# A change to a kernel

A Trainium2 kernel in raw Bass for eight cores. Each change is traced through the code before it is run; then its result is given, and at the end why.

## The inputs

From the reference program:

~~~python
kernel_name = 'mk_sandwich_d1_jaxref_4096_0e8119'
def setup_inputs(seed: int = 0):
    np.random.seed(seed)
    _w = jnp.asarray
    def _L0_attn_setup():
        import jax, jax.numpy as jnp
        import numpy as np
        from jax import lax
        BLOCK_LEN = 128
        NEG_INF = -1000000000.0
        key = jax.random.key(seed)
        ks = jax.random.split(key, 8)
        N, L, Dm = (2, 8192, 4096)
        W, H, dh = (1024, 16, 64)
        s = lambda fan: 1.0 / np.sqrt(fan)
        return {'inputs': jax.random.normal(ks[0], (N, L, Dm), jnp.float32), 'conv_w': jax.random.normal(ks[1], (3, Dm, 3 * W), jnp.float32) * s(3 * Dm), 'conv_b': jnp.zeros((3 * W,), jnp.float32), 'wq': jax.random.normal(ks[2], (W, H, dh), jnp.float32) * s(W), 'bq': jnp.zeros((H, dh), jnp.float32), 'wk': jax.random.normal(ks[3], (W, H, dh), jnp.float32) * s(W), 'bk': jnp.zeros((H, dh), jnp.float32), 'wv': jax.random.normal(ks[4], (W, H, dh), jnp.float32) * s(W), 'bv': jnp.zeros((H, dh), jnp.float32), 'wo': jax.random.normal(ks[5], (H, dh, W), jnp.float32) * s(H * dh), 'bo': jnp.zeros((W,), jnp.float32), 'proj_w': jax.random.normal(ks[6], (W, Dm), jnp.float32) * s(W), 'proj_b': jnp.zeros((Dm,), jnp.float32)}
    _L0_attn_in = _L0_attn_setup()
    def _L0_ffn_setup():
        import jax, jax.numpy as jnp
        import numpy as np
        HID, INT, LAT, NE, K = (4096, 8192, 2048, 8, 2)
        LN_EPS = 1e-05
        def _layernorm(x, gamma, beta):
            mu = jnp.mean(x, axis=-1, keepdims=True)
            var = jnp.var(x, axis=-1, keepdims=True)
            return (x - mu) * jax.lax.rsqrt(var + LN_EPS) * gamma + beta
        key = jax.random.key(seed)
        ks = jax.random.split(key, 8)
        s = lambda d: 1.0 / np.sqrt(d)
        return {'hidden_states': jax.random.normal(ks[0], (4, 2048, HID), jnp.float32), 'gate_w': jax.random.normal(ks[1], (HID, NE), jnp.float32) * s(HID), 'up_w': jax.random.normal(ks[2], (HID, INT), jnp.float32) * s(HID), 'down_w': jax.random.normal(ks[3], (INT, HID), jnp.float32) * s(INT), 'fc1_w': jax.random.normal(ks[4], (HID, LAT), jnp.float32) * s(HID), 'fc2_w': jax.random.normal(ks[5], (LAT, HID), jnp.float32) * s(LAT), 'expert_w': jax.random.normal(ks[6], (LAT, LAT), jnp.float32), 'ln_gamma': jnp.ones((HID,), jnp.float32), 'ln_beta': jnp.zeros((HID,), jnp.float32)}
    _L0_ffn_in = _L0_ffn_setup()
    _d = {
        "L0_attn_inputs": _L0_attn_in["inputs"],
        "L0_attn_conv_w": _L0_attn_in["conv_w"],
        "L0_attn_conv_b": _L0_attn_in["conv_b"],
        "L0_attn_wq": _L0_attn_in["wq"],
        "L0_attn_bq": _L0_attn_in["bq"],
        "L0_attn_wk": _L0_attn_in["wk"],
        "L0_attn_bk": _L0_attn_in["bk"],
        "L0_attn_wv": _L0_attn_in["wv"],
        "L0_attn_bv": _L0_attn_in["bv"],
        "L0_attn_wo": _L0_attn_in["wo"],
        "L0_attn_bo": _L0_attn_in["bo"],
        "L0_attn_proj_w": _L0_attn_in["proj_w"],
        "L0_attn_proj_b": _L0_attn_in["proj_b"],
        "L0_ffn_gate_w": _L0_ffn_in["gate_w"],
        "L0_ffn_up_w": _L0_ffn_in["up_w"],
        "L0_ffn_down_w": _L0_ffn_in["down_w"],
        "L0_ffn_fc1_w": _L0_ffn_in["fc1_w"],
        "L0_ffn_fc2_w": _L0_ffn_in["fc2_w"],
        "L0_ffn_expert_w": _L0_ffn_in["expert_w"],
        "L0_ffn_ln_gamma": _L0_ffn_in["ln_gamma"],
        "L0_ffn_ln_beta": _L0_ffn_in["ln_beta"],
    }
    _x0 = _d["L0_attn_inputs"]
    _d["L0_attn_inputs"] = jax.random.normal(jax.random.fold_in(jax.random.key(seed), 1), (2, 4096, 4096), dtype=_x0.dtype)
    del _x0
    return _d
~~~

## The kernel

This version passes the check below. Parts that the changes do not touch are left out, as marked.

~~~python
import numpy as np
import concourse.bass as bass
import concourse.mybir as mybir
from concourse.bass_utils import run_bass_kernel_spmd
F32 = mybir.dt.float32
BF16 = mybir.dt.bfloat16
U8 = mybir.dt.uint8
AF = mybir.ActivationFunctionType
ALU = mybir.AluOpType
AX = mybir.AxisListType
T = 1024
NT = 8
D = 4096
DC = 32
W3C = 24
WDC = 8
HD = 16
PAIRS = 8
INTC = 64
LATC = 16
NE = 8
EPS = 1e-5
NEG = -1e9
POOL_B = 220928
CO_ID_BF = 0
CO_ID_F32 = 256
CO_MASK = 768
CO_ONES_BF = 1024
CO_STAGE = 1280
CO_ONES_F32 = 1792
# ... lines 31 to 46 stand in the diff
R_QT = 118528
R_KT = 134912
R_O = (151296, 200448)
R_WO = 159488
R_ATTNW = 175872
# ... lines 52 to 86 left out
E_EXP = 32
# ... lines 88 to 91 left out
GF = 7
GU = 32
# ... lines 94 to 107 left out
def fill_units():
    v = [("v", b, hv, "D") for b in range(NT) for hv in range(2)]
    out = [("k", p, 0, "A") for p in range(PAIRS)] + [("q", p, 0, "A") for p in range(PAIRS)]
    out += v[0:8]
    out += [("k", p, 1, "A") for p in range(PAIRS)] + [("q", p, 1, "A") for p in range(PAIRS)]
    out += v[8:16]
    out += [("o", m, 0, "A") for m in range(WDC)] + [("o", m, 1, "A") for m in range(WDC)]
    return out
UNITS = fill_units()
STEP_UNITS = (4, 4, 4, 3, 3, 3, 3, 3, 3, 2, 2, 2, 1, 1, 1, 1)
STEP_FIRST = tuple(16 + sum(STEP_UNITS[:i]) for i in range(NHB + 1))
def done_by(eng, n):
    return sum(1 for x in UNITS[:n] if x[3] == eng)
def unit_at(what, chunk, half):
# ... lines 122 to 130 stand in the diff
    "pj", "pea", "pev", "lx0", "lx1", "sq1", "mv1", "r1", "x2r", "sq2", "mv2", "r2", "t2r",
    "tg", "tga", "tgv", "sp0", "sp1",
    "gwl", "ggm", "gtop", "gdg", "gbm", "gbv",
    "m1", "e1", "fh", "mx", "exv", "st0", "st1", "st2", "st3", "moel",
    "ws0", "ws1", "ws2", "ws3", "ws4", "ws5", "sm", "sw", "scp", "dq", "eu", "hc", "hd", "hl",
    "gbl", "dg", "md", "du", "da", "ds", "cva", "cra", "cvb", "crb", "cok",
    "x2a", "x2b", "x2c", "x2d", "xb", "ffa", "fin", "oa", "ob", "oc", "od",
    "tb", "tw", "tp", "to",
)
class Tally:
    def __init__(self):
        self.v = 0
# ... lines 143 to 153 stand in the diff
    dwv = nc.dram_tensor("wv", [WDC, 128, 1024], F32, kind="ExternalInput").ap()
    dwo = nc.dram_tensor("wo", [PAIRS, 128, 1024], F32, kind="ExternalInput").ap()
    dproj = nc.dram_tensor("projw", [8, 128, D], F32, kind="ExternalInput").ap()
    dgate = nc.dram_tensor("gater", [128, DC, NE], F32, kind="ExternalInput").ap()
    dup = nc.dram_tensor("upw", [INTC, 128, DC, 128], F32, kind="ExternalInput").ap()
    ddown = nc.dram_tensor("downw", [FB, NGR, 128, 2048], F32, kind="ExternalInput").ap()
    dfc1 = nc.dram_tensor("fc1w", [LATC, 128, DC, 128], F32, kind="ExternalInput").ap()
    dexp = nc.dram_tensor("expw", [LATC, 128, LATC, 128], F32, kind="ExternalInput").ap()
    dconvb = nc.dram_tensor("convb", [128, W3C], F32, kind="ExternalInput").ap()
    dbq = nc.dram_tensor("bq", [128, PAIRS], F32, kind="ExternalInput").ap()
    dbk = nc.dram_tensor("bk", [128, PAIRS], F32, kind="ExternalInput").ap()
    dbv = nc.dram_tensor("bv", [1, 1024], F32, kind="ExternalInput").ap()
    dbo = nc.dram_tensor("bo", [128, PAIRS], F32, kind="ExternalInput").ap()
    dprojb = nc.dram_tensor("projb", [128, DC], F32, kind="ExternalInput").ap()
    dgam = nc.dram_tensor("gamma", [1, D], F32, kind="ExternalInput").ap()
    dbet = nc.dram_tensor("beta", [1, D], F32, kind="ExternalInput").ap()
    didb = nc.dram_tensor("id_bf", [128, 128], BF16, kind="ExternalInput").ap()
    didf = nc.dram_tensor("id_f32", [128, 128], F32, kind="ExternalInput").ap()
    dmask = nc.dram_tensor("mask", [128, 128], BF16, kind="ExternalInput").ap()
# ... lines 173 to 177 left out
    def bF(off, cols, parts=128):
        return pool[0:parts, off : off + cols * 4].bitcast(F32)
    def bB(off, cols, parts=128):
        return pool[0:parts, off : off + cols * 2].bitcast(BF16)
    ps8 = nc.alloc_psum_tensor("ps8", [128, 4096], F32).ap()
    ps8b = ps8.bitcast(BF16)
    pbf = [ps8[:, i * 512 : (i + 1) * 512] for i in range(8)]
    pbb = [ps8b[:, i * 1024 : (i + 1) * 1024] for i in range(8)]
    id_bf = bB(CO_ID_BF, 128)
    id_f32 = bF(CO_ID_F32, 128)
    mask = bB(CO_MASK, 128)
# ... lines 189 to 191 left out
    ones_f32 = bF(CO_ONES_F32, 128)
    convbT = bF(CO_STAGE, W3C)
    boT = bF(CO_STAGE + 96, PAIRS)
    bqT = bF(CO_STAGE + 128, PAIRS)
    bkT = bF(CO_STAGE + 160, PAIRS)
    pbT = bF(CO_STAGE + 192, DC)
    pbh = bB(CO_STAGE + 320, DC)
    pbl = bB(CO_STAGE + 384, DC)
    gate_sb = bB(CO_STAGE, DC * NE)
    bv_row = bF(R_BV, 1024, parts=1)
    bvh = bB(R_BV + 4096, 1024, parts=1)
    bvl = bB(R_BV + 6144, 1024, parts=1)
    stats = bF(CO_STATS, 128)
# ... lines 205 to 223 stand in the diff
    wo_sb = bB(R_WO, PAIRS * 1024)
    vh_sb = bB(R_VH, NT * 1024)
    qT = bB(R_QT, PAIRS * 1024)
    kT = bB(R_KT, PAIRS * 1024)
    o_fm = [bB(o, PAIRS * 512) for o in R_O]
    attnW = [bB(R_ATTNW + i * 8192, PAIRS * 512) for i in range(2)]
    proj_sb = [bB(R_PROJ + f * 8192, WDC * 512) for f in range(8)]
# ... lines 231 to 233 left out
    xt = [bF(o, D) for o in R_X]
# ... lines 235 to 265 left out
    cw = [sem[f"cw{s}"] for s in range(N_CONVSL)]
# ... lines 267 to 272 left out
    def slot_free(eng, g):
        if g < E_PAIR:
            eng.wait_ge(sem["m1"], 3 + g // 2)
        elif E_EXP <= g < E_UP:
            eng.wait_ge(sem["mx"], 2 * (g - E_EXP) + 2)
        elif g < E_DOWN:
# ... lines 279 to 283 left out
        else:
            f, gr = (g - E_DOWN) // NGR, (g - E_DOWN) % NGR
            if gr < NGR - 1:
                eng.wait_ge(sem["dg"], f * (NGR - 1) + gr + 1)
# ... lines 288 to 310 stand in the diff
        sy.wait_ge(sem["fm"], len(UNITS))
        sy.dma_start(xt[1], dx[128:256]).then_inc(sem["lx1"], 16)
        for t in range(NT):
            sy.wait_ge(sem["x2r"], t + 1)
            sy.dma_start(dx2sp[t], xt[t % 2]).then_inc(sem[f"sp{t % 2}"], 16)
            if t < NT - 2:
                sy.wait_ge(sem["t2r"], t + 1)
                sy.wait_ge(sem[f"sp{t % 2}"], 16 * (t // 2 + 1))
                sy.dma_start(xt[t % 2], dx[(t + 2) * 128 : (t + 3) * 128]).then_inc(sem[f"lx{t % 2}"], 16)
# ... lines 320 to 356 left out
            sy.dma_start(dout[(4 + t) * 128 : (5 + t) * 128, pc * 2048 : (pc + 1) * 2048],
                         x2f[t][:, pc * 2048 : (pc + 1) * 2048]).then_inc(outd[t], 16)
        sy.wait_ge(outd[0], 64)
        sy.wait_ge(outd[1], 64)
# ... lines 361 to 383 stand in the diff
        po.wait_ge(sem["om"], NHB)
        for f in range(6, 8):
            po.dma_start(proj_sb[f], dproj[f]).then_inc(sem[f"pw{f}"], 16)
        po.wait_ge(sem["fm"], len(UNITS))
        po.wait_ge(sem["fa"], done_by("A", len(UNITS)))
        po.wait_ge(sem["pbr"], 32)
        po.dma_start(gate_sb, dgate.rearrange("p a b -> p (a b)")).then_inc(sem["gwl"], 16)
        for g in range(E_DOWN):
            if g == 3:
                po.wait_ge(sem["pj"], 64)
            if g == 5:
                po.wait_ge(sem["tg"], 32)
            if PREV[g] is not None:
                slot_free(po, PREV[g])
            dst = wslot[slot_of(g)].rearrange("p (a b) -> p a b", a=16)
            if g < E_PAIR:
                src = dfc1[g // 2][:, (g % 2) * 16 : (g % 2) * 16 + 16, :]
            elif g < E_EXP:
                j, (top, kh) = (g - E_PAIR) // 4, ((1, 1), (1, 0), (0, 0), (0, 1))[g % 4]
                src = dfc1[2 + j + GF * top][:, kh * 16 : kh * 16 + 16, :]
            elif g < E_UP:
                src = dexp[g - E_EXP]
            else:
                j, (top, kh) = (g - E_UP) // 4, ((1, 1), (1, 0), (0, 0), (0, 1))[g % 4]
                src = dup[j + GU * top][:, kh * 16 : kh * 16 + 16, :]
            po.dma_start(dst, src).then_inc(ws[slot_of(g)], 16)
        for g in range(E_DOWN, E_END):
            slot_free(po, PREV[g])
            f, gr = (g - E_DOWN) // NGR, (g - E_DOWN) % NGR
            po.dma_start(wslot[slot_of(g)], ddown[f % FB, gr]).then_inc(ws[slot_of(g)], 16)
            if g == E_DOWN + 4:
                po.dma_start(gb_g, dgam.broadcast_to([128, D])).then_inc(sem["gbl"], 16)
                po.dma_start(gb_b, dbet.broadcast_to([128, D])).then_inc(sem["gbl"], 16)
        for c in range(8):
            t, pc = c // 2, c % 2
            xc = x2f[t][:, pc * 2048 : (pc + 1) * 2048]
# ... lines 420 to 430 stand in the diff
            te.wait_ge(sem["fv"], done_by("D", u - 1))
        if what == "v":
            for k in range(WDC):
                te.matmul(bank, c_fm[:, (16 + k) * 1024 + c * 128 : (16 + k) * 1024 + (c + 1) * 128],
                          wv_sb[:, k * 1024 + half * 512 : k * 1024 + half * 512 + 512],
                          start=(k == 0), stop=False)
            te.matmul(bank, ones_bf, bvh[:, half * 512 : half * 512 + 512], start=False, stop=False)
            it = te.matmul(bank, ones_bf, bvl[:, half * 512 : half * 512 + 512], start=False, stop=True)
        elif what == "o":
            for k in range(PAIRS):
                it = te.matmul(bank, wo_sb[:, k * 1024 + c * 128 : k * 1024 + (c + 1) * 128],
                               o_fm[half][:, k * 512 : (k + 1) * 512], start=(k == 0), stop=(k == PAIRS - 1))
        else:
            w_sb, first = (wk_sb, 8) if what == "k" else (wq_sb, 0)
            for k in range(WDC):
                it = te.matmul(bank, w_sb[:, k * 1024 + c * 128 : k * 1024 + (c + 1) * 128],
                               c_fm[:, (first + k) * 1024 + half * 512 : (first + k) * 1024 + half * 512 + 512],
                               start=(k == 0), stop=(k == WDC - 1))
        it.then_inc(sem["fm"], 1)
    def pe_scores(te, i):
        b, par = i // 2, i % 2
# ... lines 452 to 456 left out
        for j in range(8):
# ... lines 458 to 460 left out
            c0 = par * 1024 + (j % 2) * 512 + (j // 2) * 128
            it = te.matmul(ps8[:, c0 : c0 + 128], qT[rows, cols], kT[rows, cols], start=False, stop=(j >= 6))
        it.then_inc(sem["sc"], 1)
    def pe_o_transpose(te, i):
        te.wait_ge(sem["nm"], i + 1)
        for j in range(4):
            it = te.transpose(pbb[5][:, j * 128 : (j + 1) * 128], on[i % 2][:, j * 128 : (j + 1) * 128], id_bf)
        it.then_inc(sem["ot"], 1)
    def pe_t2_group(te, t, g):
# ... lines 470 to 480 left out
        it.then_inc(sem["tg"], 1)
    def pe_gate(te, t):
        h, c0 = t // 4, (t % 4) * 128
# ... lines 484 to 488 left out
        it.then_inc(sem["ggm"], 1)
    def pe_fc1_head(te, p):
        m, h = FC1_HEAD[p]
        for kh in range(2):
# ... lines 493 to 497 left out
        it.then_inc(sem["m1"], 1)
    def pair_bank(j, i):
        return 4 + (7 * j + i) % 4
    def pe_product(te, j, i, w, x):
# ... lines 502 to 504 left out
        it.then_inc(sem["sm"], 1)
    def pe_pair(te, j):
        g = first_granule(j)
        a22, a21, a11, a12 = (wslot[slot_of(g + i)] for i in range(4))
        up = j >= GF
# ... lines 510 to 554 left out
        if up:
# ... lines 556 to 560 left out
        pe_product(te, j, 5, a21, sum6)
        te.wait_ge(sem["sw"], 5 * j + 4)
        te.wait_ge(sem["scp"], 4 * j + 3)
        if j == 0:
            te.wait_ge(sem["fh"], 5)
# ... lines 566 to 611 stand in the diff
                pe_scores(te, i + 1)
            u0, u1 = STEP_FIRST[i], STEP_FIRST[i + 1]
            mid = u0 + (u1 - u0 + 1) // 2
            if i == 10:
                te.wait_ge(sem["wo"], 16)
                te.wait_ge(sem["oe"], 8)
            for u in range(u0, mid):
                pe_unit(te, u)
# ... lines 620 to 624 left out
            for j in range(8):
                it = te.transpose(pbb[4][:, j * 128 : (j + 1) * 128], pexp[par][:, j * 128 : (j + 1) * 128], id_bf)
            it.then_inc(sem["tr"], 1)
# ... lines 628 to 630 left out
            te.wait_ge(sem["fv"], done_by("D", unit_at("v", i // 2, par) + 1))
            if i >= 1:
                te.wait_ge(sem["oe"], i)
            for j in range(8):
                c0 = (i // 2) * 1024 + (8 * par + 2 * (j % 4) + j // 4) * 64
                it = te.matmul(pbf[5][:, j * 64 : (j + 1) * 64], pts[par][:, j * 128 : (j + 1) * 128],
                               vh_sb[:, c0 : c0 + 64], start=True, stop=True)
            it.then_inc(sem["om"], 1)
# ... lines 639 to 644 left out
        for t in range(NT):
            for f in range(8):
# ... lines 647 to 656 left out
                for k in range(WDC):
                    it = te.matmul(pbf[4 + n % 4],
                                   attnW[t // 4][:, k * 512 + (t % 4) * 128 : k * 512 + (t % 4) * 128 + 128],
                                   proj_sb[f][:, k * 512 : (k + 1) * 512], start=False, stop=(k == WDC - 1))
                it.then_inc(sem["pj"], 1)
# ... lines 662 to 687 left out
        for m in range(LATC):
            g = E_EXP + m
            loaded(te, g)
            for h in range(2):
# ... lines 692 to 698 left out
                for k in range(LATC):
                    if n == 0 and k == 8:
                        te.wait_ge(sem["dq"], 8 * GF)
                    it = te.matmul(pbf[4 + (n + 1) % 4], wslot[slot_of(g)][:, k * 128 : (k + 1) * 128],
                                   lat[:, k * 1024 + h * 512 : k * 1024 + h * 512 + 512],
                                   start=(k == 0), stop=(k == LATC - 1))
                it.then_inc(sem["mx"], 1)
# ... lines 706 to 708 left out
        for f in range(16):
            ps = f // FB
            for gr in range(NGR):
# ... lines 712 to 719 left out
                for t in range(4):
                    bk = (f % 2) * 4 + t
                    if gr == 0 and f >= 2:
                        te.wait_ge(sem["da"], 4 * (f - 2) + t + 1)
                    for j in range(4):
# ... lines 725 to 729 left out
                        it = te.matmul(pbf[bk], lhs, wslot[slot_of(g)][:, j * 512 : (j + 1) * 512],
                                       start=(k == 0), stop=(k == 79))
                    if gr == NGR - 1:
                        it.then_inc(sem["md"], 1)
                if gr < NGR - 1:
# ... lines 735 to 758 stand in the diff
            se.wait_ge(sem["fm"], u + 1)
            if what == "q":
                se.activation(qT[:, c * 1024 + half * 512 : c * 1024 + half * 512 + 512], bank, AF.Identity,
                              bias=bqT[:, c : c + 1], scale=0.125).then_inc(sem["fa"], 1)
            elif what == "k":
                se.activation(kT[:, c * 1024 + half * 512 : c * 1024 + half * 512 + 512], bank, AF.Identity,
                              bias=bkT[:, c : c + 1], scale=1.0).then_inc(sem["fa"], 1)
            else:
                se.activation(attnW[half][:, c * 512 : (c + 1) * 512], bank, AF.Identity,
                              bias=boT[:, c : c + 1], scale=1.0).then_inc(sem["fa"], 1)
        def exp_heads(i, heads):
            par = i % 2
            for j in heads:
                it = se.activation(pexp[par][:, j * 128 : (j + 1) * 128],
# ... lines 773 to 779 stand in the diff
        exp_heads(0, range(8)).then_inc(sem["ex"], 1)
        for i in range(NHB):
            mine = [u for u in range(STEP_FIRST[i], STEP_FIRST[i + 1]) if UNITS[u][3] == "A"]
            if i + 1 < NHB:
                se.wait_ge(sem["mx8"], i + 2)
# ... lines 785 to 787 left out
            for q in range(4):
                if i + 1 < NHB:
                    it = exp_heads(i + 1, range(2 * q, 2 * q + 2))
                    if q == 3:
                        it.then_inc(sem["ex"], 1)
# ... lines 793 to 800 left out
        def proj_evac(t, f):
            n = t * 8 + f
            se.wait_ge(sem["pj"], n + 1)
            se.activation(at[t][:, f * 512 : (f + 1) * 512], pbf[4 + n % 4], AF.Identity,
                          accum_out=asum[t % 2][:, f : f + 1]).then_inc(sem["pea"], 1)
        def t2_evac(t, g):
            se.wait_ge(sem["tg"], 4 * t + g + 1)
            dst = t2T[t // 4].rearrange("p (k c) -> p k c", k=DC)[:, g * 8 : g * 8 + 8,
                                                                (t % 4) * 128 : (t % 4) * 128 + 128]
            se.activation(dst, pbb[g % 2].rearrange("p (a b) -> p a b", a=8), AF.Identity).then_inc(sem["tga"], 1)
        def tile_rstd(t, col, ready, done):
            st = lnst[t % 2]
            se.wait_ge(sem[ready], t + 1)
            se.activation(st[:, col + 1 : col + 2], st[:, col : col + 1], AF.Ln, bias=EPS, scale=1.0).then_inc(
                sem["ach"], 1)
            se.wait_ge(sem["ach"], ach.up())
            se.activation(st[:, col + 1 : col + 2], st[:, col + 1 : col + 2], AF.Exp, bias=0.0,
                          scale=-0.5).then_inc(sem[done], 1)
        for t in range(NT + 2):
            v, w = t - 1, t - 2
            if 0 <= v < NT:
                se.wait_ge(sem["pev"], 5 * v + 5)
                se.wait_ge(sem["pea"], 3 * v + 3)
                src = at[v] if v < 4 else at[v].rearrange("p (k c) -> p k c", k=DC)
                se.activation(junk_sq(v), src, AF.Square, accum_out=lnst[v % 2][:, 0:1]).then_inc(sem["sq1"], 1)
# ... lines 826 to 836 left out
            if 0 <= v < NT:
                se.wait_ge(sem["x2r"], v + 1)
                se.activation(at[v], xt[v % 2], AF.Square, accum_out=lnst[v % 2][:, 8:9]).then_inc(sem["sq2"], 1)
                tile_rstd(v, 10, "mv2", "r2")
        def copy_out(j, i, dst):
            se.wait_ge(sem["sm"], 7 * j + i + 1)
            se.activation(dst, pbf[pair_bank(j, i)], AF.Identity).then_inc(sem["scp"], 1)
        def square_relu(j, i, dst):
            bank = pbf[pair_bank(j, i)]
            se.activation(bank, bank, AF.Relu).then_inc(sem["ach"], 1)
            se.wait_ge(sem["ach"], ach.up())
            se.activation(dst, bank, AF.Square).then_inc(sem["eu"], 1)
        se.wait_ge(sem["t2r"], NT)
# ... lines 850 to 876 left out
        def evac_stats(f):
            ps, fb = f // FB, f % FB
            for t in range(4):
                bk = (f % 2) * 4 + t
                se.wait_ge(sem["du"], 4 * f + t + 1)
                se.activation(pbf[bk], pbf[bk], AF.Identity, accum_out=part[:, 0, t, fb : fb + 1]).then_inc(
                    sem["ach"], 1)
                se.wait_ge(sem["ach"], ach.up())
                se.activation(pbf[bk], pbf[bk], AF.Square, accum_out=part[:, 1, t, fb : fb + 1]).then_inc(
                    sem["ach"], 1)
                se.wait_ge(sem["ach"], ach.up())
                se.activation(pbf[bk], ut[ps][t][:, fb * 512 : (fb + 1) * 512], AF.Square,
                              accum_out=part[:, 3, t, fb : fb + 1]).then_inc(sem["da"], 1)
        def coef_rstd(ps):
            se.wait_ge(sem["cva"], ps + 1)
            se.activation(cf[2], cf[1], AF.Ln, bias=EPS, scale=1.0).then_inc(sem["ach"], 1)
            se.wait_ge(sem["ach"], ach.up())
            se.activation(cf[2], cf[2], AF.Exp, bias=0.0, scale=-0.5).then_inc(sem["cra"], 1)
            se.wait_ge(sem["cvb"], ps + 1)
            se.activation(cf[4], cf[3], AF.Ln, bias=EPS, scale=1.0).then_inc(sem["ach"], 1)
            se.wait_ge(sem["ach"], ach.up())
            se.activation(cf[4], cf[4], AF.Exp, bias=0.0, scale=-0.5).then_inc(sem["crb"], 1)
# ... lines 899 to 901 left out
        for f in range(8, 16):
            if f < 12:
# ... lines 904 to 906 left out
                se.activation(x2f[t % 2], x2f[t % 2], AF.Identity, bias=cf[7][:, t : t + 1], scale=1.0).then_inc(
# ... lines 908 to 911 left out
        for c in range(8):
            t, pc = c // 2, c % 2
            if c >= 2:
                se.wait_ge(sem["tp"], c - 1)
            se.activation(wtail[c % 2], gb_g[:, pc * 2048 : (pc + 1) * 2048], AF.Identity,
# ... lines 917 to 964 stand in the diff
            ve.tensor_copy(vh_sb[:, b * 1024 + hv * 512 : b * 1024 + hv * 512 + 512],
                           pbf[6 + u % 2]).then_inc(sem["fv"], 1)
        def row_max(i):
            par = i % 2
            ve.wait_ge(sem["sc"], i + 1)
            ve.reduce_max(negm[par], ps8[:, par * 1024 : par * 1024 + 1024].rearrange("p (h c) -> p h c", h=8),
                          axis=AX.X, negate=True).then_inc(sem["mx8"], 1)
        def o_evac(i):
            b, hf = i // 2, i // 8
            ve.wait_ge(sem["ot"], i + 1)
            dst = o_fm[hf].rearrange("p (k c) -> p k c", k=PAIRS)
            ve.tensor_copy(dst[:, 4 * (i % 2) : 4 * (i % 2) + 4, (b % 4) * 128 : (b % 4) * 128 + 128],
                           pbb[5].rearrange("p (a c) -> p a c", a=8)[:, 0:4]).then_inc(sem["oe"], 1)
        row_max(0)
        for i in range(NHB):
            par = i % 2
# ... lines 981 to 992 left out
            ve.tensor_copy(pts[par], pbb[4]).then_inc(sem["pt"], 1)
# ... lines 994 to 997 left out
            ve.reciprocal(linv[par], lsum[par]).then_inc(sem["rl"], 1)
            ve.wait_ge(sem["rl"], i + 1)
            ve.wait_ge(sem["om"], i + 1)
            ve.tensor_tensor(on[par].rearrange("p (h e) -> p h e", h=8),
                             pbf[5].rearrange("p (h e) -> p h e", h=8),
                             linv[par].unsqueeze(2).broadcast_to([128, 8, 64]), ALU.mult).then_inc(sem["nm"], 1)
        o_evac(NHB - 1)
        def proj_evac(t, f):
            n = t * 8 + f
            ve.wait_ge(sem["pj"], n + 1)
            ve.tensor_scalar(at[t][:, f * 512 : (f + 1) * 512], pbf[4 + n % 4], 1.0, 0.0, ALU.mult, ALU.add,
                             accum_out=asum[t % 2][:, f : f + 1]).then_inc(sem["pev"], 1)
        def t2_evac(t, g):
# ... lines 1011 to 1013 left out
            ve.tensor_copy(dst, pbb[g % 2].rearrange("p (a b) -> p a b", a=8)).then_inc(sem["tgv"], 1)
        for t in range(NT + 2):
# ... lines 1016 to 1024 left out
            if 0 <= v < NT:
# ... lines 1026 to 1028 left out
                ve.reduce_sum(st[:, 5:6], asum[v % 2], axis=AX.X).then_inc(sem["vch"], 1)
                ve.wait_ge(sem["vch"], vch.up())
                ve.tensor_scalar(st[:, 1:2], st[:, 5:6], 1.0 / D, None, ALU.mult).then_inc(sem["vch"], 1)
                ve.wait_ge(sem["vch"], vch.up())
                ve.tensor_tensor(st[:, 6:7], st[:, 1:2], st[:, 1:2], ALU.mult).then_inc(sem["vch"], 1)
                ve.wait_ge(sem["vch"], vch.up())
# ... lines 1035 to 1041 left out
                                        ALU.mult).then_inc(sem["vch"], 1)
# ... lines 1043 to 1054 left out
                ve.wait_ge(sem["vch"], vch.v)
                ve.tensor_scalar(st[:, 9:10], st[:, 7:8], 1.0 / D, None, ALU.mult).then_inc(sem["vch"], 1)
                ve.wait_ge(sem["vch"], vch.up())
                ve.tensor_tensor(st[:, 6:7], st[:, 9:10], st[:, 9:10], ALU.mult).then_inc(sem["vch"], 1)
                ve.wait_ge(sem["vch"], vch.up())
# ... lines 1060 to 1141 left out
        ve.tensor_copy(logi, pbf[2][:, 0 : NT * NE]).then_inc(sem["vch"], 1)
        ve.wait_ge(sem["vch"], vch.up())
        for t in range(NT):
            it = ve.max(top8[:, t * NE : (t + 1) * NE], logi[:, t * NE : (t + 1) * NE])
        it.then_inc(sem["vch"], 1)
        ve.wait_ge(sem["vch"], vch.up())
        top3 = top8.rearrange("p (t e) -> p t e", t=NT)
        ve.tensor_tensor(rw8.unsqueeze(2), top3[:, :, 0:1], top3[:, :, 1:2], ALU.add).then_inc(sem["vch"], 1)
        ve.wait_ge(sem["vch"], vch.up())
# ... lines 1151 to 1184 left out
            ins.then_inc(sem["vch"], 1)
            ve.wait_ge(sem["vch"], vch.up())
# ... lines 1187 to 1213 left out
        def coefs(ps):
# ... lines 1215 to 1241 left out
            ve.tensor_tensor(cf[7], cf[7], shift[:, 4 * ps : 4 * ps + 4], ALU.add).then_inc(sem["cok"], 1)
# ... lines 1243 to 1247 left out
        for f in range(8, 16):
            if f < 12:
# ... lines 1250 to 1254 left out
                ve.scalar_tensor_tensor(x2, gb_b, cf[4][:, t : t + 1], x2, ALU.mult, ALU.add).then_inc(
# ... lines 1256 to 1258 left out
        for c in range(9):
            if c < 8:
# ... lines 1261 to 1264 left out
                ve.scalar_tensor_tensor(x2f[t][:, cs], gb_b[:, cs], cf[4][:, t : t + 1], x2f[t][:, cs],
                                        ALU.mult, ALU.add).then_inc(sem["tb"], 1)
            if c >= 1:
# ... lines 1268 to 1270 left out
                ve.scalar_tensor_tensor(x2f[t][:, cs], ut[1][t][:, cs], cf[5][:, t : t + 1], x2f[t][:, cs],
                                        ALU.mult, ALU.add).then_inc(sem["to"], 1)
# ... lines 1273 to 1278 left out
def prep_weights(inp):
    w = {}
    cw = np.asarray(inp["L0_attn_conv_w"])
# ... lines 1282 to 1293 left out
    w["downw"] = np.ascontiguousarray(
        np.concatenate([np.asarray(inp["L0_ffn_down_w"]), np.asarray(inp["L0_ffn_fc2_w"])], axis=0)
        .reshape(NGR, 4, 128, FB, 512).transpose(3, 0, 2, 1, 4).reshape(FB, NGR, 128, 2048))
    w["fc1w"] = np.ascontiguousarray(
        np.asarray(inp["L0_ffn_fc1_w"]).reshape(DC, 128, LATC, 128).transpose(2, 1, 0, 3))
    w["expw"] = np.ascontiguousarray(
        np.asarray(inp["L0_ffn_expert_w"]).reshape(LATC, 128, LATC, 128).transpose(2, 1, 0, 3))
    w["convb"] = np.ascontiguousarray(np.asarray(inp["L0_attn_conv_b"]).reshape(W3C, 128).T)
    w["bq"] = np.ascontiguousarray(np.asarray(inp["L0_attn_bq"]).reshape(PAIRS, 128).T)
    w["bk"] = np.ascontiguousarray(np.asarray(inp["L0_attn_bk"]).reshape(PAIRS, 128).T)
    w["bv"] = np.ascontiguousarray(np.asarray(inp["L0_attn_bv"]).reshape(1, 1024))
    w["bo"] = np.ascontiguousarray(np.asarray(inp["L0_attn_bo"]).reshape(PAIRS, 128).T)
    w["projb"] = np.ascontiguousarray(np.asarray(inp["L0_attn_proj_b"]).reshape(128, DC))
# ... lines 1307 to 1312 stand in the diff
    w["mask"] = np.where(tril, np.float32(0.0), np.float32(NEG)).astype(ml_dtypes.bfloat16)
    return w
def core_in_map(inp, w, core):
# ... lines 1316 to 1328 stand in the diff
    w = prep_weights(inputs)
    nc = build()
    in_maps = [core_in_map(inputs, w, c) for c in range(8)]
    res = run_bass_kernel_spmd(nc, in_maps, core_ids=list(range(8)))
    out = np.concatenate([res.results[c]["out"] for c in range(8)], axis=0)
    return out.reshape(2, 4096, D)
~~~

## The check

Each version is built for the chip and then run in the instruction-level simulator with its race detector on. The run must end, and the outputs must be finite and agree with the reference within bounds. A version can fail by a data race, a semaphore race, a deadlock, NaN or inf, wrong values, a read of memory that it has not written, or a refusal by the build. The simulator fills memory that was never written with NaN and refuses most reads of bytes that still belong to an earlier tile. The race detector takes semaphore waits and drains, with what follows from them, as order. Queue order serves between TensorE's matmuls and transposes, except in the row-tile case below; on another engine it does not order a compute instruction's write after an earlier compute instruction's read, whatever the distance. It also counts as data races, when nothing orders them, two engines on one PSUM bank and 32-partition quadrant, reads included; two matmuls from different row tiles of one tiling mode into one bank and quadrant; and two Pool instructions in which different Q7 cores both read or both write the same 16 partitions, the cores being counted from each operand's start partition. A wait on an engine's compute instruction covers its earlier compute instructions. Most reads of SBUF or PSUM bytes last written under another tensor's name are refused, padding included.

## Change 1, to the kernel above

~~~diff
--- before.py
+++ after.py
@@ -31,16 +31,23 @@
 CO_STATS = 2304
 CO_SMALL = 3072
 F_JUNK = 768
-R_T1T = 3712
+R_FORMS = (3840, 36608, 118528, 151296)
 R_CFM = 69376
 RA_XIN = (69376, 85760)
 RA_T1S = (102144, 110336)
-R_CONVSL = 118528
-N_CONVSL = 5
-RA_TRASH = 159488
-R_WQ = 159488
-R_WK = 175872
+R_CONVSL = 184064
+N_CONVSL = 6
+R_CSUM = 208640
+R_CW2 = 212736
+R_CB = 216832
+R_CC = 218880
+R_TMAT = 216832
+R_WK = 3840
+R_WQ = 20224
 R_BV = 192256
+TP = 62
+NTILE = 9
+NPH = 2 * W3C
 R_PROJ = 3840
 R_WV = 36608
 R_VH = 52992
@@ -122,9 +129,9 @@
     return [x[0:3] for x in UNITS].index((what, chunk, half))
 SEMS = (
     "cst", "cstv", "vch", "ach", "ones",
-    "ax0", "ax1", "asq", "av", "ar", "an", "atr", "atc",
-    "cw0", "cw1", "cw2", "cw3", "cw4", "cm", "cev",
-    "wq", "wk", "wv", "wo",
+    "ax0", "ax1", "av", "ar", "an", "atr", "atc",
+    "cw0", "cw1", "cw2", "cw3", "cw4", "cw5", "cp", "cwv", "ccb", "cev", "bvl",
+    "wq", "wk", "wk2", "wv", "wo",
     "fm", "fa", "fv",
     "sc", "mx8", "ex", "tr", "pt", "rl", "om", "nm", "ot", "oe",
     "pw0", "pw1", "pw2", "pw3", "pw4", "pw5", "pw6", "pw7", "pbt", "pbr",
@@ -143,11 +150,20 @@
     def up(self):
         self.v += 1
         return self.v
+def transform():
+    t = np.zeros((128, 4, TP), np.float32)
+    for j in range(TP):
+        t[2 * j, 0, j], t[2 * j + 2, 0, j] = 1.0, -1.0
+        t[2 * j + 1, 1, j], t[2 * j + 2, 1, j] = 0.5, 0.5
+        t[2 * j + 2, 2, j], t[2 * j + 1, 2, j] = 0.5, -0.5
+        t[2 * j + 3, 3, j], t[2 * j + 1, 3, j] = 1.0, -1.0
+    return t.reshape(128, 4 * TP)
 def build():
     nc = bass.Bass("TRN2", target_bir_lowering=False, dynamic_dma_scratch_size=DMA_RING)
     sem = {n: nc.alloc_semaphore(name=n) for n in SEMS}
-    dx = nc.dram_tensor("x", [T, D], F32, kind="ExternalInput").ap()
-    dxh = nc.dram_tensor("xhalo", [2, D], F32, kind="ExternalInput").ap()
+    dxp = nc.dram_tensor("xpad", [T + 4, D], F32, kind="ExternalInput").ap()
+    dx = dxp[1 : T + 1]
+    dtm = nc.dram_tensor("tmat", [128, 4 * TP], BF16, kind="ExternalInput").ap()
     dwconv = nc.dram_tensor("wconv", [W3C, 3, 128, DC, 128], F32, kind="ExternalInput").ap()
     dwq = nc.dram_tensor("wq", [WDC, 128, 1024], F32, kind="ExternalInput").ap()
     dwk = nc.dram_tensor("wk", [WDC, 128, 1024], F32, kind="ExternalInput").ap()
@@ -205,19 +221,26 @@
     small = bF(CO_SMALL, 112)
     eps_col = bF(CO_SMALL + 448, 1)
     nc.const_aps.register(F32, EPS, eps_col)
-    s_sum, s_sq, s_mu, s_var, s_r = (stats[:, i : i + 1] for i in range(5))
+    s_bn = stats[:, 0:48].rearrange("p (a b) -> p a b", a=8)
+    s_mv = stats[:, 48:50]
+    s_r = stats[:, 50:51]
     negm = [stats[:, 16 + 8 * i : 24 + 8 * i] for i in range(2)]
     lsum = [stats[:, 32 + 8 * i : 40 + 8 * i] for i in range(2)]
     linv = [stats[:, 48 + 8 * i : 56 + 8 * i] for i in range(2)]
     asum = [stats[:, 64 + 8 * i : 72 + 8 * i] for i in range(2)]
     lnst = [stats[:, 80 + 16 * i : 96 + 16 * i] for i in range(2)]
-    t1T = bB(R_T1T, DC * 1026)
-    t1T3 = t1T.rearrange("p (k c) -> p k c", k=DC)
-    trashA = bF(RA_TRASH, D)
     xin = [bF(o, D) for o in RA_XIN]
     t1s = [bB(o, D) for o in RA_T1S]
+    tmat = bB(R_TMAT, 4 * TP).rearrange("p (f c) -> p f c", f=4)
     c_fm = bB(R_CFM, W3C * 1024)
-    conv_sl = [bB(R_CONVSL + s * 8192, DC * 128) for s in range(N_CONVSL)]
+    forms = [bB(o, DC * 512) for o in R_FORMS]
+    forms12 = bB(R_FORMS[0], 2 * DC * 512).rearrange("p (f k c) -> p f k c", f=2, k=DC)
+    forms34 = bB(R_FORMS[2], 2 * DC * 512).rearrange("p (f k c) -> p f k c", f=2, k=DC)
+    conv_sl = [bB(R_CONVSL + s * 4096, 2048) for s in range(N_CONVSL)]
+    csum02 = bB(R_CSUM, 2048)
+    cw2 = bB(R_CW2, 2048)
+    c_b = bF(R_CB, 512)
+    c_c = bF(R_CC, 512)
     wq_sb = bB(R_WQ, WDC * 1024)
     wk_sb = bB(R_WK, WDC * 1024)
     wv_sb = bB(R_WV, WDC * 1024)
@@ -288,23 +311,15 @@
             else:
                 eng.wait_ge(sem["md"], 4 * f + 4)
     def sp_program(sy):
-        sy.dma_start(id_bf, didb).then_inc(sem["cst"], 16)
-        sy.dma_start(id_f32, didf).then_inc(sem["cst"], 16)
-        sy.dma_start(mask, dmask).then_inc(sem["cst"], 16)
-        sy.dma_start(bv_row, dbv).then_inc(sem["cst"], 16)
-        sy.dma_start(convbT, dconvb).then_inc(sem["cst"], 16)
-        sy.dma_start(boT, dbo).then_inc(sem["cst"], 16)
-        sy.dma_start(pbT, dprojb).then_inc(sem["cst"], 16)
-        sy.dma_start(bqT, dbq).then_inc(sem["cst"], 16)
-        sy.dma_start(bkT, dbk).then_inc(sem["cst"], 16)
-        for t in range(NT):
+        for t in range(NTILE):
             if t >= 2:
                 sy.wait_ge(sem["an"], t - 1)
-            sy.dma_start(xin[t % 2], dx[t * 128 : (t + 1) * 128]).then_inc(sem[f"ax{t % 2}"], 16)
-        sy.wait_ge(sem["cstv"], 4)
-        sy.dma_start(xin[0][0:2], dxh).then_inc(sem["ax0"], 16)
+            r0 = 2 * TP * t if t < NTILE - 1 else T + 4 - 128
+            sy.dma_start(xin[t % 2], dxp[r0 : r0 + 128]).then_inc(sem[f"ax{t % 2}"], 16)
+        sy.wait_ge(sem["cp"], 4 * NPH)
+        sy.dma_start(bv_row, dbv).then_inc(sem["bvl"], 16)
         sy.wait_ge(sem["om"], NHB)
-        sy.wait_ge(sem["cstv"], 4)
+        sy.wait_ge(sem["cstv"], 2)
         sy.dma_start(pbrow[0:1].rearrange("o (p c) -> o p c", p=128), pbh).then_inc(sem["pbr"], 16)
         sy.dma_start(pbrow[1:2].rearrange("o (p c) -> o p c", p=128), pbl).then_inc(sem["pbr"], 16)
         sy.dma_start(xt[0], dx[0:128]).then_inc(sem["lx0"], 16)
@@ -361,23 +376,32 @@
         sy.wait_ge(outd[2], 32)
         sy.wait_ge(outd[3], 32)
     def pool_program(po):
-        for g in range(W3C * 3):
-            s = g % N_CONVSL
-            if g >= N_CONVSL:
-                po.wait_ge(sem["cm"], 2 * ((g - N_CONVSL) // 3) + 2)
-            po.dma_start(conv_sl[s], dwconv[g // 3, g % 3].rearrange("p a b -> p (a b)")).then_inc(cw[s], 16)
+        for n in range(3 * NPH):
+            p, i = n // 3, n % 3
+            if n == 0:
+                po.wait_ge(sem["ax0"], 48)
+            if n >= N_CONVSL:
+                q = p - 2
+                po.wait_ge(sem["cp"], 4 * q + (1, 3, 4)[i])
+                if i == 0:
+                    po.wait_ge(sem["cwv"], 3 * q + 1)
+            po.dma_start(conv_sl[n % N_CONVSL].rearrange("p (a b) -> p a b", a=16),
+                         dwconv[p // 2, i][:, (p % 2) * 16 : (p % 2) * 16 + 16, :]).then_inc(cw[n % N_CONVSL], 16)
+        po.wait_ge(sem["cp"], 4 * NPH - 3)
+        wk3 = wk_sb.rearrange("p (k c) -> p k c", k=WDC)
+        po.dma_start(wk3[:, :, 0:512], dwk.rearrange("k p c -> p k c")[:, :, 0:512]).then_inc(sem["wk"], 16)
+        po.dma_start(wk3[:, :, 512:1024], dwk.rearrange("k p c -> p k c")[:, :, 512:1024]).then_inc(sem["wk2"], 16)
         po.dma_start(wq_sb.rearrange("p (k c) -> p k c", k=WDC), dwq.rearrange("k p c -> p k c")).then_inc(
             sem["wq"], 16)
-        po.dma_start(wk_sb.rearrange("p (k c) -> p k c", k=WDC), dwk.rearrange("k p c -> p k c")).then_inc(
-            sem["wk"], 16)
-        po.wait_ge(sem["cm"], 48)
+        po.wait_ge(sem["cp"], 4 * NPH - 2)
         po.dma_start(wv_sb.rearrange("p (k c) -> p k c", k=WDC), dwv.rearrange("k p c -> p k c")).then_inc(
             sem["wv"], 16)
+        po.wait_ge(sem["cp"], 4 * NPH)
+        po.dma_start(wo_sb.rearrange("p (k c) -> p k c", k=PAIRS), dwo.rearrange("k p c -> p k c")).then_inc(
+            sem["wo"], 16)
+        po.wait_ge(sem["fm"], unit_at("q", 7, 1) + 1)
         for f in range(4):
             po.dma_start(proj_sb[f], dproj[f]).then_inc(sem[f"pw{f}"], 16)
-        po.wait_ge(sem["fm"], unit_at("q", 7, 1) + 1)
-        po.dma_start(wo_sb.rearrange("p (k c) -> p k c", k=PAIRS), dwo.rearrange("k p c -> p k c")).then_inc(
-            sem["wo"], 16)
         po.wait_ge(sem["fm"], unit_at("v", 7, 1) + 1)
         for f in range(4, 6):
             po.dma_start(proj_sb[f], dproj[f]).then_inc(sem[f"pw{f}"], 16)
@@ -420,11 +444,13 @@
             po.wait_ge(sem["tw"], c + 1)
             po.wait_ge(sem["tb"], c + 1)
             po.tensor_tensor(xc, xc, wtail[c % 2], ALU.add).then_inc(sem["tp"], 1)
+    def conv_bank(m, q):
+        return 4 * ((m + 1) % 2) + q
     def pe_unit(te, u):
         what, c, half, _ = UNITS[u]
         bank = pbf[6 + u % 2]
         if u < 2:
-            te.wait_ge(sem["cev"], 48)
+            te.wait_ge(sem["cev"], W3C - 1)
         elif UNITS[u - 2][3] == "A":
             te.wait_ge(sem["fa"], done_by("A", u - 1))
         else:
@@ -566,46 +592,52 @@
         pe_product(te, j, 6, a12, sum7)
     def pe_program(te):
         te.wait_ge(sem["cst"], 144)
-        for t in range(NT + 1):
+        for t in range(NTILE):
             te.wait_ge(sem["an"], t + 1)
-            for g in range(8):
-                n = 8 * t + g
+            c0 = 0 if t < NTILE - 1 else 46
+            for g in range(4):
+                n = 4 * t + g
                 if n >= 2:
-                    te.wait_ge(sem["atc"], n - 1)
-                for j in range(4):
-                    ch = g * 4 + j
-                    it = te.transpose(pbb[4 + g % 2][:, j * 128 : (j + 1) * 128],
-                                      t1s[t % 2][:, ch * 128 : (ch + 1) * 128], id_bf)
+                    te.wait_ge(sem["atc"], 2 * (n - 1))
+                for j in range(8):
+                    ch = g * 8 + j
+                    b0 = (g % 2) * 2048 + j * 256
+                    dst = ps8[:, b0 : b0 + 4 * TP].rearrange("p (f c) -> p f c", f=4)
+                    it = te.matmul(dst[:, :, c0:TP], t1s[t % 2][:, ch * 128 : (ch + 1) * 128], tmat[:, :, c0:TP],
+                                   start=True, stop=True)
                 it.then_inc(sem["atr"], 1)
-        te.wait_ge(sem["atc"], 72)
-        for m in range(W3C):
-            for half in range(2):
-                n = 2 * m + half
-                bk = n % 4
-                if n >= 4:
-                    te.wait_ge(sem["cev"], n - 3)
-                for dw in range(3):
-                    g = m * 3 + dw
-                    if half == 0:
-                        te.wait_ge(cw[g % N_CONVSL], 16 * (g // N_CONVSL + 1))
-                    sl = conv_sl[g % N_CONVSL]
-                    base = half * 512 + dw
-                    for k in range(DC):
-                        it = te.matmul(pbf[bk], sl[:, k * 128 : (k + 1) * 128],
-                                       t1T[:, k * 1026 + base : k * 1026 + base + 512],
-                                       start=(dw == 0 and k == 0), stop=(dw == 2 and k == DC - 1))
-                it.then_inc(sem["cm"], 1)
-        te.wait_ge(sem["cev"], 48)
-        te.wait_ge(sem["cstv"], 4)
+        te.wait_ge(sem["atc"], 8 * NTILE)
+        for p in range(NPH):
+            m, kh = p // 2, p % 2
+            for q in range(4):
+                if kh == 0 and m >= 2:
+                    te.wait_ge(sem["cev"], m - 1)
+                if q == 0:
+                    te.wait_ge(cw[3 * p % N_CONVSL], 16 * (3 * p // N_CONVSL + 1))
+                elif q < 3:
+                    te.wait_ge(sem["cwv"], 3 * p + q + 1)
+                w = (conv_sl[3 * p % N_CONVSL], cw2, conv_sl[(3 * p + 1) % N_CONVSL],
+                     conv_sl[(3 * p + 2) % N_CONVSL])[q]
+                for j in range(16):
+                    k = kh * 16 + j
+                    it = te.matmul(pbf[conv_bank(m, q)], w[:, j * 128 : (j + 1) * 128],
+                                   forms[q][:, k * 512 : (k + 1) * 512], start=(k == 0), stop=(k == DC - 1))
+                it.then_inc(sem["cp"], 1)
+        te.wait_ge(sem["cstv"], 2)
         te.wait_ge(sem["ones"], 2)
         te.wait_ge(sem["wk"], 16)
-        for u in range(8):
+        for u in range(4):
+            pe_unit(te, u)
+        te.wait_ge(sem["wk2"], 16)
+        for u in range(4, 8):
             pe_unit(te, u)
         te.wait_ge(sem["wq"], 16)
         for u in range(8, 16):
             pe_unit(te, u)
+        te.wait_ge(sem["cev"], W3C)
         pe_scores(te, 0)
         te.wait_ge(sem["wv"], 16)
+        te.wait_ge(sem["cstv"], 3)
         for i in range(NHB):
             par = i % 2
             if i + 1 < NHB:
@@ -735,24 +767,45 @@
                     it.then_inc(sem["dg"], 1)
     def act_program(se):
         ach = Tally()
-        def rstd(var_sem, var_count, done_sem):
-            se.wait_ge(sem[var_sem], var_count)
-            se.activation(s_r, s_var, AF.Ln, bias=EPS, scale=1.0).then_inc(sem["ach"], 1)
+        se.dma_start(id_bf, didb).then_inc(sem["cst"], 16)
+        se.dma_start(tmat, dtm.rearrange("p (f c) -> p f c", f=4)).then_inc(sem["cst"], 16)
+        se.dma_start(id_f32, didf).then_inc(sem["cst"], 16)
+        se.dma_start(mask, dmask).then_inc(sem["cst"], 16)
+        se.dma_start(convbT, dconvb).then_inc(sem["cst"], 16)
+        se.dma_start(boT, dbo).then_inc(sem["cst"], 16)
+        se.dma_start(pbT, dprojb).then_inc(sem["cst"], 16)
+        se.dma_start(bqT, dbq).then_inc(sem["cst"], 16)
+        se.dma_start(bkT, dbk).then_inc(sem["cst"], 16)
+        se.wait_ge(sem["cstv"], 1)
+        def rstd(t):
+            se.wait_ge(sem["av"], t + 1)
+            se.activation(s_r, s_mv[:, 1:2], AF.Ln, bias=EPS, scale=1.0).then_inc(sem["ach"], 1)
             se.wait_ge(sem["ach"], ach.up())
-            se.activation(s_r, s_r, AF.Exp, bias=0.0, scale=-0.5).then_inc(sem[done_sem], 1)
-        se.wait_ge(sem["cstv"], 1)
-        for t in range(NT + 1):
-            se.wait_ge(sem[f"ax{t % 2}"], 16 * (t // 2 + 1))
-            if t >= 2:
-                se.wait_ge(sem["atr"], 8 * (t - 1))
-            se.activation(t1s[t % 2], xin[t % 2], AF.Square, accum_out=s_sq).then_inc(sem["asq"], 1)
-            rstd("av", t + 1, "ar")
+            se.activation(s_r, s_r, AF.Exp, bias=0.0, scale=-0.5).then_inc(sem["ar"], 1)
+        rstd(0)
+        for t in range(NTILE):
+            c0 = 0 if t < NTILE - 1 else 46
+            p0 = TP * t + c0 if t < NTILE - 1 else 512 - TP + c0
+            for g in range(4):
+                n = 4 * t + g
+                se.wait_ge(sem["atr"], n + 1)
+                b0 = (g % 2) * 2048
+                src = ps8[:, b0 : b0 + 2048].rearrange("p (k c) -> p k c", k=8)[:, :, 0 : 4 * TP]
+                src = src.rearrange("p k (f c) -> p f k c", f=4)
+                for dst, f in ((forms12, 0), (forms34, 2)):
+                    se.activation(dst[:, :, g * 8 : g * 8 + 8, p0 : p0 + TP - c0], src[:, f : f + 2, :, c0:TP],
+                                  AF.Identity).then_inc(sem["atc"], 1)
+                if g == 2 and t + 1 < NTILE:
+                    rstd(t + 1)
         se.wait_ge(sem["cst"], 144)
-        for n in range(48):
-            m, half = n // 2, n % 2
-            se.wait_ge(sem["cm"], n + 1)
-            se.activation(c_fm[:, m * 1024 + half * 512 : m * 1024 + half * 512 + 512], pbf[n % 4],
-                          AF.Identity, bias=convbT[:, m : m + 1], scale=1.0).then_inc(sem["cev"], 1)
+        for m in range(W3C):
+            se.wait_ge(sem["cp"], 8 * m + 6)
+            if m >= 1:
+                se.wait_ge(sem["cev"], m)
+            se.activation(c_b, pbf[conv_bank(m, 1)], AF.Identity, bias=convbT[:, m : m + 1],
+                          scale=1.0).then_inc(sem["ccb"], 1)
+            se.wait_ge(sem["cp"], 8 * m + 7)
+            se.activation(c_c, pbf[conv_bank(m, 2)], AF.Identity).then_inc(sem["ccb"], 1)
         def evac_unit(u):
             what, c, half, _ = UNITS[u]
             bank = pbf[6 + u % 2]
@@ -773,7 +826,7 @@
                                    ps8[:, par * 1024 + j * 128 : par * 1024 + (j + 1) * 128], AF.Exp,
                                    bias=negm[par][:, j : j + 1], scale=1.0, accum_out=lsum[par][:, j : j + 1])
             return it
-        se.wait_ge(sem["cstv"], 4)
+        se.wait_ge(sem["cstv"], 2)
         for u in range(16):
             evac_unit(u)
         se.wait_ge(sem["mx8"], 1)
@@ -917,48 +970,60 @@
                           bias=cf[7][:, t : t + 1], scale=cf[6][:, t : t + 1]).then_inc(sem["tw"], 1)
     def dve_program(ve):
         vch = Tally()
-        def mean_var(sq_sem, sq_count, done_sem):
-            ve.wait_ge(sem["vch"], vch.v)
-            ve.tensor_scalar(s_mu, s_sum, 1.0 / D, None, ALU.mult).then_inc(sem["vch"], 1)
-            ve.wait_ge(sem["vch"], vch.up())
-            ve.tensor_tensor(s_var, s_mu, s_mu, ALU.mult).then_inc(sem["vch"], 1)
-            ve.wait_ge(sem["vch"], vch.up())
-            ve.wait_ge(sem[sq_sem], sq_count)
-            ve.tensor_scalar(s_var, s_sq, 1.0 / D, s_var, ALU.mult, ALU.subtract).then_inc(sem[done_sem], 1)
         ve.memset(eps_col, EPS).then_inc(sem["cstv"], 1)
         ve.memset(ones_f32, 1.0).then_inc(sem["ones"], 1)
         ve.memset(ones2, 1.0).then_inc(sem["ones"], 1)
+        for t in range(NTILE):
+            par = t % 2
+            ve.wait_ge(sem[f"ax{par}"], 16 * (t // 2 + 1))
+            for i in range(8):
+                it = ve.bn_stats(s_bn[:, i], xin[par][:, i * 512 : (i + 1) * 512])
+            it.then_inc(sem["vch"], 1)
+            ve.wait_ge(sem["vch"], vch.up())
+            ve.bn_aggr(s_mv, s_bn).then_inc(sem["av"], 1)
+            ve.wait_ge(sem["ar"], t + 1)
+            if t >= 2:
+                ve.wait_ge(sem["atr"], 4 * (t - 1))
+            ve.tensor_scalar(t1s[par], xin[par], s_mv[:, 0:1], s_r, ALU.subtract, ALU.mult).then_inc(sem["an"], 1)
+        def conv_weights(p):
+            g0, g1, g2 = (conv_sl[(3 * p + i) % N_CONVSL] for i in range(3))
+            for i in range(3):
+                n = 3 * p + i
+                ve.wait_ge(cw[n % N_CONVSL], 16 * (n // N_CONVSL + 1))
+            ve.tensor_tensor(csum02, g0, g2, ALU.add).then_inc(sem["cwv"], 1)
+            ve.wait_ge(sem["cwv"], 3 * p + 1)
+            if p >= 1:
+                ve.wait_ge(sem["cp"], 4 * p - 2)
+            ve.tensor_tensor(cw2, csum02, g1, ALU.add).then_inc(sem["cwv"], 1)
+            ve.tensor_tensor(g1, csum02, g1, ALU.subtract).then_inc(sem["cwv"], 1)
+            ve.wait_ge(sem["cwv"], 3 * p + 3)
+        def conv_out(m):
+            y = c_fm[:, m * 1024 : (m + 1) * 1024].rearrange("p (c two) -> p two c", two=2)
+            ba, bd = pbf[conv_bank(m, 0)], pbf[conv_bank(m, 3)]
+            ve.wait_ge(sem["cp"], 8 * m + 8)
+            ve.wait_ge(sem["ccb"], 2 * m + 2)
+            ve.tensor_tensor(ba, ba, c_b, ALU.add).then_inc(sem["vch"], 1)
+            ve.tensor_tensor(bd, bd, c_b, ALU.add).then_inc(sem["vch"], 1)
+            ve.wait_ge(sem["vch"], vch.up())
+            ve.tensor_tensor(y[:, 0], ba, c_c, ALU.add).then_inc(sem["vch"], 1)
+            ve.wait_ge(sem["vch"], vch.up())
+            vch.up()
+            ve.tensor_tensor(y[:, 1], bd, c_c, ALU.subtract).then_inc(sem["cev"], 1)
+        conv_weights(0)
         ve.wait_ge(sem["cst"], 144)
-        ve.tensor_copy(bvh, bv_row).then_inc(sem["vch"], 1)
-        ve.wait_ge(sem["vch"], vch.up())
-        ve.tensor_tensor(bvl, bv_row, bvh, ALU.subtract).then_inc(sem["cstv"], 1)
         ve.tensor_copy(pbh, pbT).then_inc(sem["vch"], 1)
         ve.wait_ge(sem["vch"], vch.up())
         ve.tensor_scalar(bqT, bqT, 0.125, None, ALU.mult)
         ve.tensor_tensor(pbl, pbT, pbh, ALU.subtract).then_inc(sem["cstv"], 1)
-        for t in range(NT + 1):
-            par = t % 2
-            if t == NT:
-                ve.wait_ge(sem["an"], t)
-                ve.memset(xin[par], 0.0).then_inc(sem["cstv"], 1)
-            ve.wait_ge(sem[f"ax{par}"], 16 * (t // 2 + 1))
-            ve.tensor_scalar(trashA, xin[par], 1.0, 0.0, ALU.mult, ALU.add, accum_out=s_sum).then_inc(
-                sem["vch"], 1)
-            vch.up()
-            mean_var("asq", t + 1, "av")
-            ve.wait_ge(sem["ar"], t + 1)
-            ve.tensor_scalar(t1s[par], xin[par], s_mu, s_r, ALU.subtract, ALU.mult).then_inc(sem["an"], 1)
-            for g in range(8):
-                n = 8 * t + g
-                ve.wait_ge(sem["atr"], n + 1)
-                src3 = pbb[4 + g % 2].rearrange("p (a b) -> p a b", a=8)
-                if t < NT:
-                    ve.tensor_copy(t1T3[:, g * 4 : g * 4 + 4, 1 + t * 128 : 1 + (t + 1) * 128],
-                                   src3[:, 0:4]).then_inc(sem["atc"], 1)
-                else:
-                    ve.tensor_copy(t1T3[:, g * 4 : g * 4 + 4, 0:1], src3[:, 0:4, 0:1])
-                    ve.tensor_copy(t1T3[:, g * 4 : g * 4 + 4, 1025:1026],
-                                   src3[:, 0:4, 1:2]).then_inc(sem["atc"], 1)
+        for p in range(1, NPH):
+            conv_weights(p)
+            if p >= 2 and p % 2 == 0:
+                conv_out(p // 2 - 1)
+        conv_out(W3C - 1)
+        ve.wait_ge(sem["bvl"], 16)
+        ve.tensor_copy(bvh, bv_row).then_inc(sem["vch"], 1)
+        ve.wait_ge(sem["vch"], vch.up())
+        ve.tensor_tensor(bvl, bv_row, bvh, ALU.subtract).then_inc(sem["cstv"], 1)
         def evac_v(u):
             _, b, hv, _ = UNITS[u]
             ve.wait_ge(sem["fm"], u + 1)
@@ -1307,6 +1372,7 @@
     w["gamma"] = np.ascontiguousarray(np.asarray(inp["L0_ffn_ln_gamma"]).reshape(1, D))
     w["beta"] = np.ascontiguousarray(np.asarray(inp["L0_ffn_ln_beta"]).reshape(1, D))
     import ml_dtypes
+    w["tmat"] = transform().astype(ml_dtypes.bfloat16)
     w["id_bf"] = np.eye(128, dtype=ml_dtypes.bfloat16)
     w["id_f32"] = np.eye(128, dtype=np.float32)
     tril = np.tril(np.ones((128, 128), bool))
@@ -1316,13 +1382,10 @@
     x_full = np.asarray(inp["L0_attn_inputs"])
     n, part = core // 4, core % 4
     s0 = part * 1024
-    x = np.ascontiguousarray(x_full[n, s0 : s0 + 1024])
-    halo = np.zeros((2, D), np.float32)
-    if s0 > 0:
-        halo[0] = x_full[n, s0 - 1]
-    if s0 + T < 4096:
-        halo[1] = x_full[n, s0 + T]
-    m = {"x": x, "xhalo": halo}
+    x = np.zeros((T + 4, D), np.float32)
+    lo, hi = max(s0 - 1, 0), min(s0 + T + 1, 4096)
+    x[lo - s0 + 1 : hi - s0 + 1] = x_full[n, lo:hi]
+    m = {"xpad": x}
     m.update(w)
     return m
 def kernel(**inputs):
~~~

### Trace

1. The hunks in order.
- Constants: `R_FORMS` (four 32768-byte buffers), six 4096-byte `conv_sl` slots, `csum02`, `cw2`, `c_b`, `c_c`, `tmat` over `c_b`, `R_WK`/`R_WQ` moved.
- `SEMS`: `asq`, `cm` go; `cw5`, `cp`, `cwv`, `ccb`, `bvl`, `wk2` come.
- `transform`, `xpad`, `tmat`: the Winograd input transform. Stats views: `s_bn`, `s_mv`, `s_r`.
- SP: nine x tiles, `bv_row` late. Pool: half-depth weight DMAs, attention weights gated by `cp`.
- PE: transform matmuls, then 48 phases of four products. ACT: constant DMAs, form evacuation, `c_b`/`c_c`.
- DVE: `bn_stats`, `conv_weights`, `conv_out`. Host: `xpad`, `tmat`.

2. Is the algebra right? The forms are d0-d2, (d1+d2)/2, (d2-d1)/2, d3-d1, and the weights are g0, g0+g1+g2, g0-g1+g2, g2. `conv_out` gives y0 = A+B+C and y1 = D+B-C, with the bias inside `c_b`. These are the two convolution outputs. Pairs: eight tiles of 62 give 496; the last tile starts at row 900, so its pair j is 450+j, and `c0` = 46 gives 496..511, written at `p0` = 512-62+46 = 496. Its highest weighted row is 900+125 = 1025, the last real row. Zero halo rows normalise to 0. The values agree.

3. Space: 3840+65536 = 69376; `c_fm` ends at 118528; forms 2 and 3 end at 184064; slots end at 208640; `csum02` 212736; `cw2` 216832; `c_b` 218880; `c_c` 220928, exactly `POOL_B`. Nothing spills.

4. The normalisation loop. With t=0, `bn_stats` fills eight groups of six, and `vch` is waited on before `bn_aggr`. Can `bn_aggr` of tile 1 overwrite `s_mv` while `tensor_scalar` of tile 0 still reads it? The `vch` wait on the last `bn_stats` of tile 1 covers every earlier DVE instruction, so that order holds. `s_r` is rewritten only after `av`, later still. `t1s` is rewritten at t=2 after `atr` ≥ 4, all of tile 0. Tile 8 waits for `ax0` = 80, five DMAs. `xin` reuse waits for `an`.

5. Transform in PSUM. Each j takes 248 fp32 inside a 256-column half bank, eight of them spanning four banks; g parity picks banks 0-3 or 4-7. At n=2 PE waits `atc` ≥ 2, both evacuations of n=0; at n=35, 68, covering n=33. The final wait is 72 = 36·2. `cst` gets nine DMAs, 144, `tmat` included. `c_b` lands over `tmat` only after `cp` ≥ 6, which follows every transform. No conflict.

6. Conv banks. m=0 uses 4-7, m=1 uses 0-3, m=2 waits `cev` ≥ 1. ACT reads bank q=1 at `cp` ≥ 8m+6 and q=2 at 8m+7; DVE waits 8m+8 and `ccb` ≥ 2m+2. ACT overwrites `c_b` only once `cev` ≥ m. In `conv_out` each instruction has one PSUM input. The first `vch` wait orders ba, the second orders bd, and the extra `vch.up()` keeps the tally equal to three increments. Drained correctly.

7. Slot refill. n=6 is p=2, i=0: `cp` ≥ 1 and `cwv` ≥ 1, so PE and DVE have read g0. i=1 waits `cp` ≥ 3, after PE q=2, which itself waited `cwv` ≥ 3. i=2 waits `cp` ≥ 4. At p=47 the values are 181, 183, 184. Each slot has its own `cw` semaphore. Refills are ordered.

8. `conv_weights`, by hand for p=0. It waits for the three slots, then
`ve.tensor_tensor(csum02, g0, g2, ALU.add).then_inc(sem["cwv"], 1)` and a wait for `cwv` ≥ 1. Then:
`ve.tensor_tensor(cw2, csum02, g1, ALU.add).then_inc(sem["cwv"], 1)`
`ve.tensor_tensor(g1, csum02, g1, ALU.subtract).then_inc(sem["cwv"], 1)`
The first reads `g1`, slot 1 (188160..192255); the second writes the same bytes. What orders that write after that read? The only wait between `csum02` and the pair is `cp` ≥ 4p-2, for p ≥ 1, and it stands before both. The wait for `cwv` ≥ 3p+3 comes after both. Nothing stands between the two lines.

9. Does DVE queue order close it? Under the check's rule, queue order on an engine other than TensorE does not order a write after an earlier read. The Trainium skill's VectorE page on same-engine dependencies warns that the per-instruction DRAIN is a start-to-start gap and not a data-visibility fence; what it measures there is read-after-write, so the deciding rule for this pair is the check's own. The second instruction's own in-place read of `g1` is a separate matter; the hazard is the previous instruction's read. It recurs for p=23 (slot 4) and p=47 (slot 4), in every phase.

10. Could the `csum02` reuse be a second case? The write at p+1 follows the wait for `cwv` ≥ 3p+3, covering both reads. `cw2` at p=1 waits `cp` ≥ 2, its PE reader in phase 0. Those hold, in contrast with `g1`.

11. Remaining places. `wk`/`wq` over forms 0 wait `cp` ≥ 189 = 4·47+1, the last q=0 product; `wv` over forms 1 waits 190; `wo` over forms 3 waits 192. Units 0 and 1 use banks 6 and 7 after `cev` ≥ 23, which frees m=22's banks; m=23 is in 0-3, and `cev` ≥ 24 precedes `pe_scores`. `wk2` precedes units 4-7. `bvl` is ready at `cstv` = 3, waited on before v units; `cstv` = 2 covers the scaled `bqT`. `c_fm` overwrites `xin` only after `cp` ≥ 8, downstream of all `an`. No cycle of waits appears: `conv_weights(p)` depends only on phases before p.

12. Weighing. Arithmetic, space, banks and the other hand-offs close. One fault remains, present on every schedule from phase 0: the write of `g1` by the subtract against the read of `g1` by the add for `cw2`, both on DVE with no wait between. The expected outcome is a reported data race in `conv_weights`, even if the values would come out right.

Verdict before the run: it fails with a data race (chance of passing: 10 in 100).

### Result

The version passed the check. It also gave the right result on a Trainium2 chip.

## Why change 1 passed

A near version failed with a data race:

~~~text
PsumBankConflict: PSUM bank conflict (core 0): PE WRITE(ps8) and the earlier DVE READ(ps8) both use PSUM bank 0, partitions 0-31, and nothing orders them: the earlier instruction is DVE instruction #335 and engine PE is only synchronized with DVE instructions through #332.
Prior Instruction I-21843 : DVE TensorTensor out=[dt.bfloat16@pool_set+58240:[[110464, 128], [2, 512]]] in=[dt.float32@ps8_set:[[4096, 128], [1, 512]], dt.float32@pool_set+54720:[[55232, 128], [1, 512]]] op=AluOpType.add  update:S[vch]++1
[cut]
~~~

From that version to this one:

~~~diff
--- before.py
+++ after.py
@@ -635,7 +635,7 @@
         for u in range(8, 16):
             pe_unit(te, u)
+        te.wait_ge(sem["cev"], W3C)
         pe_scores(te, 0)
         te.wait_ge(sem["wv"], 16)
-        te.wait_ge(sem["cev"], W3C)
         te.wait_ge(sem["cstv"], 3)
         for i in range(NHB):
~~~

The easiest place to break is the hand-over of the conv banks to attention. For m=23, `conv_bank` gives 4·(24 % 2) = 0, so its products sit in banks 0-3. `pe_scores(te, 0)` writes columns from 0, in banks 0 and 1. `te.wait_ge(sem["cev"], W3C)` before it waits for the last `conv_out`; units 0 and 1 need only `W3C - 1`, because they use banks 6 and 7.

The near version put that wait after `pe_scores`. Its DVE count is 3 memsets, 90 tile instructions, 3 bias instructions, 144 in `conv_weights` and 92 in 23 calls of `conv_out`: 332 up to the last `conv_weights`, which PE covers through `cwv`. Numbers 333 and 334 add `c_b`; 335 is the `y[:, 0]` add, matching the message's output step 2 and `vch`. PE's write to bank 0 met that read unordered. The rule, one bank and quadrant with two engines, is in the message and the PSUM page.

The `g1` subtract passed. It reads `g1` itself, so its write likely counts as following its own in-order read; no message confirms this.

The trace in hindsight. Steps 8, 9 and 12 made `ve.tensor_tensor(g1, csum02, g1, ALU.subtract)` a certain race. Step 9 set aside "The second instruction's own in-place read of `g1`" without asking whether that read changes the pair: the writer must itself read those bytes, on the same queue, after the add's read. It then treated the check's rule as decisive for this form, and the run did not report it. The VectorE page's measured hazard is read-after-write, and it says a next op starts only once the pipe empties, or earlier if not held, so it did not establish this race.

Step 11 did reach the bank hand-over and closed it with `cev` ≥ 24, correctly, but ranked it among the remaining places. Step 8's "The only wait between `csum02` and the pair" leaves out the wait for `cwv` ≥ 3p+1 that the step itself had named; that wait also stands before both lines, so it does not order them. Step 2's "last real row" fits the host code: row 1025 is the right halo row, one past the core's own rows 1 to 1024, and the last that the host fills from the sequence (it stays zero on a core that ends one).

To carry over. When alternating PSUM banks are handed to a new phase, work out which banks the last trip holds and find a wait for its final reader before the first new write. Do not call an in-place update that rereads the same bytes a certain same-engine race on the general write-after-read rule alone.
